# A change to a kernel

A Trainium2 kernel in raw Bass. Each change is traced through the code before it is run; then its result is given, and at the end why.

## The inputs

From the reference program:

~~~python
kernel_name = 'mk_early_fusion_embed_d1_tok_img512_r4_c27e4c'
~~~

The reference program's inputs, by name, type and shape:

~~~text
x: float32 [64, 3, 224, 224]
x_txt: int32 [64, 77]
L0_tok_W: float32 [128, 2352]
L0_tok_b: float32 [128]
L0_tok_class_token: float32 [1, 128]
L0_tok_pos_embed: float32 [65, 128]
L0_txt_p: float32 [1]
L0_attn_Wl: float32 [16, 128, 128]
L0_attn_bl: float32 [16, 128]
L0_attn_Wq: float32 [16, 128, 32]
L0_attn_Wk: float32 [16, 128, 32]
L0_attn_Wv: float32 [16, 128, 32]
L0_attn_Wo: float32 [128, 512]
L0_attn_bo: float32 [128]
L0_ffn_gate_w: float32 [16, 128]
L0_ffn_re_w1: float32 [16, 128, 512]
L0_ffn_re_b1: float32 [16, 512]
L0_ffn_re_w2: float32 [16, 512, 128]
L0_ffn_re_b2: float32 [16, 128]
L0_ffn_se_w1: float32 [2, 128, 512]
L0_ffn_se_b1: float32 [2, 512]
L0_ffn_se_w2: float32 [2, 512, 128]
L0_ffn_se_b2: float32 [2, 128]
~~~

## The kernel

This version passes the check below. Parts that the changes do not touch are left out, as marked.

~~~python
import concourse.bass as bass
from concourse import mybir
from contextlib import ExitStack
F32 = mybir.dt.float32
BF16 = mybir.dt.bfloat16
I32 = mybir.dt.int32
U32 = mybir.dt.uint32
ALU = mybir.AluOpType
ACT = mybir.ActivationFunctionType
AX = mybir.AxisListType
IMAGES, CHANNELS, SIDE = 64, 3, 224
GRID, PATCH = 8, 28
D = 128
PATCHES = GRID * GRID
# ... lines 15 to 21 stand in the diff
MAIN = 128
TAIL = SEQ - MAIN
EXPERTS, SHARED, HIDDEN, TOPK = 16, 2, 512, 4
ALL_EXPERTS = EXPERTS + SHARED
FB = HIDDEN // 128
TILES = TOKENS // 128
PASS = 2 * 128
PASSES = -(-TOKENS // PASS)
PADDED = PASSES * PASS
DISPATCHED = PADDED // 128
STEPS = 6
SLOT_TILES = -(-(TOKENS * TOPK // 128 + EXPERTS) // STEPS) * STEPS
# ... lines 34 to 37 left out
ROW = D + 1
MASKED = -1e30
LN_EPS = 1e-5
TREE_LEVELS = 6
def build(nc, x, x_txt, tok_W, tok_b, tok_cls, tok_pos, txt_p, Wl, bl, Wq, Wk, Wv, Wo, bo,
          gate_w, re_w1, re_b1, re_w2, re_b2, se_w1, se_b1, se_w2, se_b2, out):
    ctx = ExitStack()
    with ctx:
        def sb(name, shape, dt=F32):
            return ctx.enter_context(nc.sbuf_tensor(name, shape, dt))
        def sem(name):
            return ctx.enter_context(nc.semaphore(name))
        bank = [ctx.enter_context(nc.psum_tensor(f"bank{i}", [128, 512], F32)) for i in range(8)]
        hT = sb("hT", [D, PADDED])
# ... lines 52 to 58 stand in the diff
        centre = sb("centre", [128, 128])
        mean_of = sb("mean_of", [128, 128])
        eps_col = sb("eps_col", [128, 1])
        posT = sb("posT", [D, 1 + PATCHES])
        patch_b = sb("patch_b", [D, 1])
        poly = sb("poly", [D, 1])
        qkv_w = sb("qkv_w", [D, 3, HEADS, HD])
        qkv_b = sb("qkv_b", [128, 3 * QUADS])
        woT = sb("woT", [128, QUADS, D])
        out_b = sb("out_b", [D, 1])
        head_rows = sb("head_rows", [128, QH])
        gate_wT = sb("gate_wT", [D, EXPERTS])
        b1T = sb("b1T", [128, ALL_EXPERTS * FB])
        b2_rows = sb("b2_rows", [ALL_EXPERTS, D])
# ... lines 73 to 79 stand in the diff
        wqkv_sb = region[:, o:o + HEADS * 3 * HD].rearrange("p (h c d) -> p h c d", h=HEADS, c=3)
        o += HEADS * 3 * HD
        wo_sb = region[:, o:o + HEADS * HD]
        assert o + HEADS * HD <= W_ELEMS
        tokens_in, patchw_in, attnw_in, ffnb_in = (sem(n) for n in ("tokens_in", "patchw_in", "attnw_in", "ffnb_in"))
        pool_const = sem("pool_const")
        dve_const = sem("dve_const")
        zero_rows = sem("zero_rows")
        setup_mm = sem("setup_mm")
        setup_ev = sem("setup_ev")
        fold_mm = sem("fold_mm")
        fold_ev = sem("fold_ev")
        passed = sem("passed")
# ... lines 93 to 106 stand in the diff
        posc = sb("posc", [D, 2])
        def setup_loads(sp):
            sp.dma_start(tok_i[:, :], x_txt).then_inc(tokens_in, 16)
            sp.dma_start(p_row[:, :], txt_p.rearrange("(a n) -> a n", a=1)).then_inc(tokens_in, 16)
            sp.dma_start(w_raw, tok_W).then_inc(patchw_in, 16)
# ... lines 112 to 118 stand in the diff
            wo_sets = wo_sb.rearrange("p (c e a n) -> p c a e n", c=2, a=2, e=2)
            wo_quads = Wo.rearrange("p (c a e n) -> p c a e n", c=2, a=2, e=2)
# ... lines 121 to 123 left out
            sp.dma_start(bl_raw, bl).then_inc(attnw_in, 16)
            sp.dma_start(bo_col[:, :], bo.rearrange("(p a) -> p a", a=1)).then_inc(attnw_in, 16)
            sp.dma_start(gate_raw, gate_w).then_inc(ffnb_in, 16)
            sp.dma_start(b1_raw[0:EXPERTS * FB, :], re_b1.rearrange("e (f p) -> (e f) p", p=128)).then_inc(ffnb_in, 16)
            sp.dma_start(b1_raw[EXPERTS * FB:ALL_EXPERTS * FB, :],
                         se_b1.rearrange("e (f p) -> (e f) p", p=128)).then_inc(ffnb_in, 16)
# ... lines 130 to 135 stand in the diff
                                    base=0, pattern=[[-1, 128]], channel_multiplier=1).then_inc(pool_const, 1)
            nc.gpsimd.memset(mean_of[:, :], 1.0 / D).then_inc(pool_const, 1)
            nc.gpsimd.memset(eps_col[:, :], LN_EPS).then_inc(pool_const, 1)
            pool.wait_ge(pool_const, 4)
# ... lines 140 to 170 stand in the diff
                                            wqkv_sb[:, 4 * j + k, :, :], start=True, stop=True)
                last.then_inc(fold_mm, 1)
# ... lines 173 to 179 stand in the diff
                    if c == 2:
                        g, q = 2 * (g // 2) + q // 2, 2 * (g % 2) + q % 2
                    last = nc.tensor.matmul(bank[5][32 * q:32 * q + 32, c * QUADS + g:c * QUADS + g + 1],
                                            wqkv_sb[:, h, c, :], blT[:, h:h + 1], start=True, stop=True)
            last.then_inc(fold_mm, 1)
            pe.wait_ge(fold_ev, QUADS + 2)
            for k in range(QUADS):
# ... lines 187 to 193 stand in the diff
            nc.vector.tensor_copy(poly_row[:, 1:2], p_row[:, :]).then_inc(dve_const, 1)
            n, done = 2, 2
            while n < D:
                dve.wait_ge(dve_const, done)
                nc.vector.tensor_tensor(poly_row[:, n:n + 1], poly_row[:, n // 2:n // 2 + 1],
                                        poly_row[:, n // 2:n // 2 + 1], ALU.mult).then_inc(dve_pow, 1)
                dve.wait_ge(dve_pow, done - 1)
                nc.vector.tensor_scalar(poly_row[:, n + 1:2 * n], poly_row[:, 1:n], poly_row[:, n:n + 1], None,
                                        ALU.mult).then_inc(dve_const, 1)
                n, done = 2 * n, done + 1
            dve.wait_ge(patchw_in, 64)
            nc.vector.tensor_tensor(clsT_src, cls_raw, pos_raw[0:1, :], ALU.mult).then_inc(dve_const, 1)
            nc.vector.memset(head_rows[:, :], 0.0).then_inc(dve_const, 1)
# ... lines 207 to 226 stand in the diff
                dve.wait_ge(fold_mm, j + 1)
                nc.vector.tensor_copy(qkv_w[:, :, QH * j:QH * j + QH, :],
                                      bank[j][:, 0:QH * 96].rearrange("p (h c d) -> p c h d", h=QH, c=3)).then_inc(fold_ev, 1)
            dve.wait_ge(fold_mm, QUADS + 1)
            nc.vector.tensor_copy(woT[:, :, :], bank[4][:, :].rearrange("p (k d) -> p k d", k=QUADS)).then_inc(fold_ev, 1)
            dve.wait_ge(fold_mm, QUADS + 2)
# ... lines 233 to 239 stand in the diff
        def carve(n, parts=128):
            a = work[0:parts, wk[0]:wk[0] + n]
            wk[0] += n
# ... lines 243 to 247 left out
        step = carve(TEXT, IMAGES)
# ... lines 249 to 256 left out
        HALF = 4
        TURNS_1 = IMAGES // (2 * HALF)
# ... lines 259 to 261 left out
        tree_bc = xT[0:TEXT, 0:IMAGES * TEXT].bitcast(BF16).rearrange("p (k b t) -> p k b t", k=2, t=TEXT)
# ... lines 263 to 273 left out
        def tree_rows_dve(dve):
            n = [0]
            def link(ins):
                n[0] += 1
                ins.then_inc(tree_row, 1)
# ... lines 279 to 283 left out
            link(nc.vector.tensor_scalar(step, push, 2.0, -1.0, ALU.mult, ALU.add))
            link(nc.vector.memset(qlen[:, 0:1], 2.0))
            link(nc.vector.tensor_tensor_scan(qlen[:, 1:], step[:, 1:], ones_row[:, 1:], 2.0, ALU.add, ALU.max))
# ... lines 287 to 302 left out
            assert n[0] == TREE_ROW, n[0]
        TREE_ROW = 21
        def tree_sp(sp):
# ... lines 306 to 308 left out
            for k in range(2):
                src = tree_dram[k:k + 1, :, :].rearrange("k b t -> k (b t)").to_broadcast([TEXT, IMAGES * TEXT])
                sp.dma_start(xT[0:TEXT, 0:IMAGES * TEXT].bitcast(BF16)[:, k * IMAGES * TEXT:(k + 1) * IMAGES * TEXT],
                             src).then_inc(tree_in, 16)
# ... lines 313 to 318 stand in the diff
            last.then_inc(tree_colmm, 1)
            pe.wait_ge(tree_col, 2)
            with pe.Fori(0, TURNS_1) as i:
                patch_piece(pe, i, 0)
                for lv in range(TREE_LEVELS):
                    w = 2 << lv
                    lo, hi = (0, TEXT + w) if lv < TREE_LEVELS - 1 else (TEXT, TEXT + w)
                    for u in range(2):
                        if lv == 0:
                            pe.wait_ge(tree_start[u], 3 * (i + 1))
                            pe.wait_ge(tree_h[u], i + 1)
                        else:
                            pe.wait_ge(tree_ev[u], i * 11 + 2 * lv)
                            pe.wait_ge(tree_pw[u], i * 5 + lv)
                        for b in range(HALF):
                            last = nc.tensor.matmul(bank[2 * u][0:TEXT, b * (hi - lo):(b + 1) * (hi - lo)],
                                                    par_t[u][:, b, 0:TEXT], seq_t[u][:, b, lo:hi], start=True, stop=True)
                        if lv < TREE_LEVELS - 1:
                            for b in range(HALF):
# ... lines 338 to 345 stand in the diff
                        last = nc.tensor.matmul(bank[2 * u + 1][:, b * TEXT:(b + 1) * TEXT], seq_t[u][:, b, TEXT:TEXT + D],
                                                identb[0:TEXT, 0:TEXT], start=True, stop=True)
                    last.then_inc(tree_mm[u], 1)
        hT_img = hT[:, 0:TOKENS].rearrange("p (b s) -> p b s", s=SEQ)
        def tree_dve(dve):
# ... lines 351 to 354 left out
            dve.wait_ge(tree_col, 1)
            nc.vector.tensor_copy(lr_cols, tree_cols[:, 2:4, :].rearrange("p k b -> p b k")).then_inc(tree_col, 1)
# ... lines 357 to 365 stand in the diff
                for u in range(2):
                    b0 = i * (2 * HALF) + u * HALF
# ... lines 368 to 374 left out
                for lv in range(TREE_LEVELS):
                    w = 2 << lv
                    for u in range(2):
                        dve.wait_ge(tree_mm[u], i * 7 + lv + 1)
                        if lv < TREE_LEVELS - 1:
                            src = bank[2 * u][0:TEXT, 0:HALF * (TEXT + w)].rearrange("p (b c) -> p b c", b=HALF)
                            nc.vector.tensor_copy(seq_t[u][:, :, 0:TEXT], src[:, :, 0:TEXT]).then_inc(tree_ev[u], 1)
                            nc.vector.tensor_copy(seq_t[u][:, :, TEXT + w:TEXT + 2 * w],
                                                  src[:, :, TEXT:TEXT + w]).then_inc(tree_ev[u], 1)
# ... lines 384 to 392 stand in the diff
                if more:
                    spread_x(nc.vector, dve, i, PIECES + 2)
# ... lines 395 to 399 left out
                                            posc[:, 1:2], None, ALU.mult).then_inc(tree_h[u], 1)
            with dve.Fori(0, TURNS_1 - 1) as i:
# ... lines 402 to 408 stand in the diff
                for lv in range(TREE_LEVELS - 1):
                    for u in range(2):
# ... lines 411 to 420 stand in the diff
            turn(TURNS_1 - 1, False)
        CHUNKS = IMAGES // CHUNK_IMAGES
        assert CHUNKS // 2 == TURNS_1
        CP = CHUNK_IMAGES * PATCHES
# ... lines 425 to 475 stand in the diff
            dve.sem_inc(patch_ev[0], 1)
            dve.sem_inc(patch_ev[1], 1)
            nc.vector.tensor_copy(hT_img[:, :, 0:1].rearrange("p b s -> p (b s)"),
                                  posc[:, 0:1].to_broadcast([D, IMAGES])).then_inc(cls_done, 1)
        def patch_out(dve, i, u):
            dve.wait_ge(piece_mm, i * PIECES + (RING + (u + 1) * (PIECES // 2)))
            nc.vector.scalar_tensor_tensor(
                hT_img[:, bass.ds(i * (2 * CHUNK_IMAGES) + u * CHUNK_IMAGES, CHUNK_IMAGES), 1:1 + PATCHES],
                bank[4 + u][:, 0:CP].rearrange("p (b t) -> p b t", b=CHUNK_IMAGES), patch_b[:, :],
                posT[:, 1:1 + PATCHES].unsqueeze(1).to_broadcast([D, CHUNK_IMAGES, PATCHES]),
# ... lines 486 to 489 left out
        fill = region[:, 0:FT * ROW].rearrange("p (j c) -> p j c", c=ROW)
        fill_ready, fill_out = sem("fill_ready"), sem("fill_out")
        SPARE = 128 * FT
        def fill_pool(pool):
            pool.wait_ge(piece_mm, RING + PIECES * TURNS_1)
            nc.gpsimd.memset(fill, 0.0).then_inc(fill_ready, 1)
            pool.wait_ge(fill_ready, 1)
            nc.gpsimd.iota(fill.bitcast(I32)[:, :, D], pattern=[[1, FT]], base=ASSIGNED,
# ... lines 498 to 505 left out
        UNITS = -(-TOKENS // LW)
        LGROUPS = 4
        PER = UNITS // LGROUPS
        norm_sems = [sem(f"ln_{n}") for n in ("centred", "copied", "squared", "var", "sd", "rs", "spread", "done")]
        class Norm:
            def __init__(self, index):
                self.units, self.groups = index * UNITS, index * LGROUPS
                self.over = self.units + UNITS
                self.centred, self.copied, self.squared, self.var, self.sd, self.rs, self.spread, self.done = norm_sems
                self.sq = [work[:, u * LW:(u + 1) * LW] for u in range(3)]
                self.sdev = work[:, 3 * LW:3 * LW + TILES]
                self.rstd = work[:, 3 * LW + TILES:3 * LW + 2 * TILES]
            def cols(self, k):
                return slice(k * LW, min(k * LW + LW, TOKENS))
# ... lines 520 to 544 left out
            def pe_spread(self, pe, c):
                pe.wait_ge(self.rs, self.groups + c + 1)
                for k in self.group(c):
                    if k >= 2:
                        pe.wait_ge(self.done, self.units + k - 1)
# ... lines 550 to 559 left out
            def act(self, act):
                for c in range(LGROUPS):
                    for k in self.group(c):
                        act.wait_ge(self.centred, self.units + k + 1)
                        n = len(self.tiles(k)) * 128
                        nc.scalar.copy(xT[:, self.cols(k)], bank[k % 2][:, 0:n]).then_inc(self.copied, 1)
# ... lines 566 to 575 left out
            def dve(self, dve):
                for c in range(LGROUPS):
# ... lines 578 to 580 left out
                    for k in self.group(c):
                        dve.wait_ge(self.spread, self.units + k + 1)
                        x = xT[:, self.cols(k)]
                        nc.vector.tensor_tensor(x, x, bank[(3, 7)[k % 2]][:, 0:len(self.tiles(k)) * 128], ALU.mult).then_inc(self.done, 1)
        norm1 = Norm(0)
        norm2 = Norm(1)
        assert LGROUPS * PER == UNITS
        wk[0] = 0
# ... lines 589 to 592 left out
        v_main = [carve(HEADS * HD) for _ in range(2)]
        v_tail = carve(QUADS * HD)
        v_own = carve(HEADS * HD).rearrange("p (r j d) -> p r j d", r=SETS, j=OWN)
        nmax, rsum, rinv = (carve(HEADS) for _ in range(3))
# ... lines 597 to 601 left out
        q_tail = carve(HEADS * BLOCK).rearrange("p (g h s) -> p g h s", g=QUADS, h=QH)
        parity = carve(2)
        assert wk[0] <= 9600, wk[0]
        QZ_AT = W_ELEMS - HEADS * SEQ - 2 * QUADS * MAIN
        k_own = region[:, QZ_AT:QZ_AT + 2 * QUADS * MAIN].rearrange("p (g e s) -> p g e s", g=QUADS, e=2)
        probsT = region[:, W_ELEMS - HEADS * SEQ:].rearrange("p (r j s) -> p r j s", r=SETS, j=OWN)
# ... lines 608 to 611 left out
        pad_ready = sem("pad_ready")
# ... lines 613 to 621 left out
        def at(i, u, per, c):
# ... lines 623 to 632 stand in the diff
            pool.wait_ge(mask_ready, 2)
# ... lines 634 to 641 left out
        def qk_fill(pe, u, j):
            for k in range(3 * j, min(3 * j + 3, 8)):
                c, g = divmod(k, QUADS)
                last = nc.tensor.matmul(bank[6 + j % 2][:, (k - 3 * j) * SEQ:(k - 3 * j + 1) * SEQ],
                                        qkv_w[:, c, QH * g:QH * g + QH, :], xs[:, u, 0:SEQ], start=True, stop=True)
# ... lines 647 to 654 left out
        def st_fill(pe, u):
            for p in range(2):
                nc.tensor.matmul(bank[6 + p][:, 0:2 * SEQ], identb[:, :], mask_tail[:, :, :], start=True, stop=False)
                for k in range(2):
                    for a in range(2):
                        last = nc.tensor.matmul(bank[6 + p][64 * a:64 * a + 64, k * SEQ:(k + 1) * SEQ],
                                                q_tail[:, 2 * p + a, 2 * k:2 * k + 2, :],
                                                qk[u][:, QUADS + 2 * p + a, :], start=False, stop=(k == 1))
# ... lines 663 to 665 left out
        def s_fill(pe, u):
            for g in range(QUADS):
# ... lines 668 to 677 left out
        def attn_pe(pe):
            pe.wait_ge(mask_dma, MASK_DMA)
            pe.wait_ge(fold_ev, FOLD_EV)
# ... lines 681 to 688 left out
            pe.wait_ge(pad_ready, PADS)
# ... lines 690 to 705 left out
            with pe.Fori(0, IMAGES // 2) as i:
                for u in range(2):
                    w = 1 - u
                    def t_fill(r):
                        if r < SETS - 1:
                            pe.wait_ge(norm_done, at(i, u, HEADS - OWN, OWN * r + OWN))
# ... lines 712 to 739 left out
                    settle(pe)
                    f_tail_fill()
                    pe.wait_ge(qk_ev, at(i, u, 3, 6))
                    settle(pe)
# ... lines 744 to 749 left out
                    settle(pe)
# ... lines 751 to 761 left out
                    settle(pe)
# ... lines 763 to 771 left out
                                                start=(r == 0), stop=(r == SETS - 1))
# ... lines 773 to 779 stand in the diff
            def spread(u):
                nc.gpsimd.tensor_tensor(q_tail[:, :, :, 0:TAIL],
                                        qk[u][:, 0:QUADS, MAIN:SEQ].unsqueeze(2).to_broadcast([128, QUADS, QH, TAIL]),
                                        head_rows[:, :].unsqueeze(1).unsqueeze(3).to_broadcast([128, QUADS, QH, TAIL]), ALU.mult).then_inc(qt_ready, 1)
            def own_keys(u):
                for e in range(2):
                    nc.gpsimd.tensor_scalar(k_own[:, :, e, :], qk[u][:, QUADS:, 0:MAIN], parity[:, e:e + 1], 0.0,
# ... lines 787 to 795 left out
            def norm(r):
                for j in range(OWN):
# ... lines 798 to 803 stand in the diff
            nc.gpsimd.memset(xs[:, :, SEQ:], 0.0).then_inc(pad_ready, 1)
            nc.gpsimd.memset(q_tail[:, :, :, TAIL:], 0.0).then_inc(pad_ready, 1)
            nc.gpsimd.memset(probsT_t[:, :, 0:MAIN], 0.0).then_inc(pad_ready, 1)
            nc.gpsimd.memset(probs_t[:, :, SEQ:], 0.0).then_inc(pad_ready, 1)
            pool.wait_ge(dve_const, SETUP_ROWS)
            nc.gpsimd.tensor_tensor(parity, head_rows[:, 0:2], head_rows[:, 2:4], ALU.add).then_inc(pad_ready, 1)
            pool.wait_ge(pad_ready, PADS)
# ... lines 811 to 820 left out
            with pool.Fori(0, IMAGES // 2) as i:
                for u in range(2):
                    w = 1 - u
                    pool.wait_ge(rinv_done, at(i, u, 4, 1))
                    settle(pool)
                    norm(0)
                    pool.wait_ge(qk_ev, at(i, u, 3, 3 + 2))
                    settle(pool)
                    spread(w)
                    pool.wait_ge(rinv_done, at(i, u, 4, 2))
                    settle(pool)
                    norm(1)
                    pool.wait_ge(rinv_done, at(i, u, 4, 3))
                    settle(pool)
                    norm(2)
                    pool.wait_ge(qk_ev, at(i, u, 3, 3 + 3))
                    settle(pool)
                    own_keys(w)
                    pool.wait_ge(v_mm, at(i, u, 2, 2 + 2))
                    settle(pool)
                    stage(w, bass.ds(i * (2 * SEQ) + (u + 3) * SEQ, SEQ))
                    pool.wait_ge(v_ev, at(i, u, 2, 2 + 2))
                    settle(pool)
                    own_values()
                    pool.wait_ge(rinvt_done, at(i, u, 1, 2))
                    settle(pool)
                    norm_tail()
        def attn_act(act):
            def v_evac(u):
                nc.scalar.copy(v_main[u], bank[7][:, :]).then_inc(v_ev, 1)
            def v_tail_evac():
                nc.scalar.copy(v_tail, bank[6][:, 0:SETS * HD]).then_inc(v_ev, 1)
# ... lines 853 to 861 left out
            act.wait_ge(pad_ready, PADS)
# ... lines 863 to 889 left out
        def attn_dve(dve):
# ... lines 891 to 910 left out
            def image(i, u, first):
# ... lines 912 to 916 left out
                def inverse(r):
                    dve.wait_ge(exp_done, at(i, u, HEADS, OWN * r + OWN))
# ... lines 919 to 974 left out
        def weights_sp(sp):
            sp.wait_ge(piece_mm, RING + PIECES * TURNS_1)
            sp.wait_ge(fold_mm, QUADS + 3)
# ... lines 978 to 988 left out
        wk[0] = 9600 - KEEP
# ... lines 990 to 996 left out
        before = carve(64).bitcast(BF16)
        ones_b = carve(64).bitcast(BF16)
        assert wk[0] <= 9600, wk[0]
        wk[0] = 0
# ... lines 1001 to 1023 left out
        def norm2_gate_pe(pe):
            t = 0
            def logits_of(c):
                nonlocal t
                pe.wait_ge(norm2.done, norm2.units + (c + 1) * PER)
                while t < min(2 * (c + 1) * PER, TILES):
                    j, n = divmod(t, GB)
                    ins = nc.tensor.matmul(bank[4 + j][:, n * EXPERTS:(n + 1) * EXPERTS],
                                           xT[:, t * 128:(t + 1) * 128], gate_wT[:, :], start=True, stop=True)
                    t += 1
                    if t % GB == 0 or t == TILES:
                        ins.then_inc(gate_mm, 1)
# ... lines 1036 to 1072 left out
        def gate_dve(dve):
            n = [0]
            def link(ins):
                n[0] += 1
                ins.then_inc(gate_v, 1)
# ... lines 1078 to 1158 left out
        wk[0] = 0
# ... lines 1160 to 1169 left out
        def shared_act(act):
            act.wait_ge(gate_done, 1)
            with act.Fori(0, PASSES // 2) as i:
                for v in range(2):
                    act.wait_ge(sh_mm, i * (2 * HIDDENS) + (v + 1) * HIDDENS)
                    nc.scalar.copy(x_pass[v], xT[:, bass.ds(i * (2 * PASS) + v * PASS, PASS)]).then_inc(pass_in, 1)
                    for e in range(SHARED):
                        for k in range(FB):
                            act.wait_ge(sh_mm, i * (2 * HIDDENS) + (v * HIDDENS + e * FB + k + 1 + 2 * HIDDENS))
                            if k == 0:
                                act.wait_ge(sh_out, i * (2 * SHARED) + (v * SHARED + e + 1))
                            nc.scalar.activation(act_s[e][:, k, :], bank[k][:, 0:PASS], ACT.Gelu,
                                                 bias=b1T[:, (EXPERTS + e) * FB + k:(EXPERTS + e) * FB + k + 1]).then_inc(sh_act, 1)
        def shared_pe(pe):
            pe.wait_ge(early_w, EARLY_W)
            with pe.Fori(0, PASSES // 2) as i:
                for v in range(2):
                    pe.wait_ge(pass_in, i * 2 + v + 1)
                    for a in range(2):
                        pe.wait_ge(send_row[a], i * 6 + (3 * v + 3))
                        nc.tensor.transpose(bank[6 + a][:, 0:128], x_pass[v][:, a * 128:(a + 1) * 128], ident[:, :]).then_inc(turn_mm[a], 1)
                    for e in range(SHARED):
                        for k in range(FB):
                            pe.wait_ge(sh_act, i * (2 * HIDDENS) + (v * HIDDENS + e * FB + k + 1))
# ... lines 1194 to 1196 left out
                    for e in range(SHARED):
                        for k in range(FB):
                            pe.wait_ge(sh_act, i * (2 * HIDDENS) + (v * HIDDENS + e * FB + k + 1 + FB))
# ... lines 1200 to 1202 left out
        def shared_dve(dve):
            dve.sem_inc(sh_mm, 2 * HIDDENS)
            dve.sem_inc(sh_act, FB)
# ... lines 1206 to 1209 left out
            def turn(i, first):
                for v in range(2):
                    for a in range(2):
# ... lines 1213 to 1216 left out
                        nc.vector.tensor_copy(send[a][:, :, 0:D], bank[6 + a][:, 0:128].unsqueeze(1).to_broadcast([128, TOPK, D])).then_inc(send_row[a], 1)
                        nc.vector.tensor_copy(send[a].bitcast(I32)[:, :, D:ROW].rearrange("p k c -> p c k"), row_of[:, tile, :]).then_inc(send_row[a], 1)
# ... lines 1219 to 1270 left out
        def routed_pe(pe):
            def turn(c, got):
                pe.wait_ge(slot_in[c % STEPS], got)
                nc.tensor.transpose(bank[c % 2][:, 0:128], slot_x[c % STEPS][:, 0:D], ident[:, :]).then_inc(turned, 1)
# ... lines 1275 to 1284 left out
            with pe.Fori(0, TURNS) as i:
                for u in range(STEPS):
# ... lines 1287 to 1290 left out
                    pe.wait_ge(r_act, i * (STEPS * FB) + (u * FB + FB))
                    hidden(u + 1)
                    pe.wait_ge(r_ev, i * STEPS + u + 1)
                    for k in range(FB):
                        pe.wait_ge(r_act, i * (STEPS * FB) + (u * FB + k + 1 + FB))
# ... lines 1296 to 1306 left out
        def routed_dve(dve):
            dve.sem_inc(r_act, FB)
# ... lines 1309 to 1314 left out
            def output_of(r):
                nc.vector.tensor_copy(y_row[r], bank[4 + r % 2][:, 0:D]).then_inc(r_ev, 1)
# ... lines 1317 to 1322 left out
            def steps(i, first):
                for u in range(STEPS):
# ... lines 1325 to 1333 left out
                    nc.vector.tensor_copy(y_to[u], slot_x[u].bitcast(U32)[:, D:ROW]).then_inc(to_ready, 1)
# ... lines 1335 to 1348 left out
        ZR, OR = 3, 4
# ... lines 1350 to 1359 left out
        def final_pe(pe):
# ... lines 1361 to 1368 left out
            pe.wait_ge(r_act, FB * (SLOT_TILES + 1))
# ... lines 1370 to 1381 left out
        def final_act(act):
            act.wait_ge(comb_const, 2)
            for j in range(CGROUPS):
# ... lines 1385 to 1388 left out
                nc.scalar.copy(combT[j % 2][0:EXPERTS, 0:m], bank[2 + j % 2][0:EXPERTS, 0:m]).then_inc(comb_ev, 1)
        y_step = sem("y_step")
        def final_dve(dve):
# ... lines 1392 to 1396 left out
            done = 0
            for j in range(CGROUPS):
# ... lines 1399 to 1402 left out
                for k in range(TOPK):
                    if k:
                        dve.wait_ge(y_step, done)
                    for t in group(j):
# ... lines 1407 to 1409 left out
                        ins = nc.vector.scalar_tensor_tensor(o, z_in[j % ZR][:, a, k, :], top_w[:, t, k:k + 1], base, ALU.mult, ALU.add)
                        if k < TOPK - 1:
                            ins.then_inc(y_step, 1)
                            done += 1
                ins.then_inc(y_add, 1)
# ... lines 1415 to 1432 left out
                sp.wait_ge(y_out[r], 16 * (-(-(CGROUPS - r) // OR)))
        block = ctx.enter_context(nc.Block())
# ... lines 1435 to 1450 stand in the diff
            gate_pool(pool)
# ... lines 1452 to 1465 left out
        def _(dve):
            setup_dve_rows(dve)
# ... lines 1468 to 1473 stand in the diff
            norm2.dve(dve)
# ... lines 1475 to 1480 left out
        def _(pe):
            setup_pe(pe)
            tree_pe(pe)
            for u in range(2):
# ... lines 1485 to 1490 stand in the diff
            norm2_gate_pe(pe)
# ... lines 1492 to 1499 left out
def kernel(**inputs):
# ... lines 1501 to 1510 left out
    args.append(nc.dram_tensor("out_0_dram", (IMAGES, SEQ, D), _mybir.dt.float32, kind="ExternalOutput").ap())
# ... lines 1512 to 1514 left out
~~~

## The check

Each version is built for the chip and then run in the instruction-level simulator with its race detector on. The run must end, and the outputs must be finite and agree with the reference within bounds. A version can fail by a data race, a semaphore race, a deadlock, NaN or inf, wrong values, a read of memory that it has not written, or a refusal by the build. The simulator fills memory that was never written with NaN and refuses most reads of bytes that still belong to an earlier tile.

## Change 1, to the kernel above

~~~diff
--- before.py
+++ after.py
@@ -15,7 +15,8 @@
 TEXT = 77
 SEQ = 1 + PATCHES + TEXT
 TOKENS = IMAGES * SEQ
-ROWS = CHANNELS * PATCH
+STRIP = 32
+PATCH_STEPS = CHANNELS * PATCH * PATCH // (4 * PATCH)
 END_TOKEN = 2
 HEADS, HD = 16, 32
 QUADS, QH = 4, 4
@@ -52,7 +53,7 @@
         xT = sb("xT", [D, TOKENS + 3 * SEQ])
         EW = 2 * HIDDEN + FB
         W_ELEMS = ALL_EXPERTS * EW
-        patch_wT = xT[:, 5000:5000 + PATCH * D].rearrange("r (k d) -> r k d", k=PATCH)
+        patch_wT = xT[:, 5000:5000 + PATCH_STEPS * D].rearrange("r (k d) -> r k d", k=PATCH_STEPS)
         region = sb("region", [128, W_ELEMS])
         ident = sb("ident", [128, 128])
         identb = sb("identb", [128, 128], BF16)
@@ -73,7 +74,7 @@
         work = sb("work", [128, 9600])
         CHUNK_IMAGES = 4
         XT = CHUNK_IMAGES * GRID * SIDE
-        x_tile = [region[0:ROWS, u * XT:(u + 1) * XT] for u in range(2)]
+        x_tile = [region[0:CHANNELS * STRIP, u * XT:(u + 1) * XT] for u in range(2)]
         o = 2 * XT
         wl_sb = region[:, o:o + HEADS * D].rearrange("p (h i) -> p h i", h=HEADS)
         o += HEADS * D
@@ -93,14 +94,16 @@
         def settle(eng):
             eng.sem_inc(passed, 1)
         w_raw = hT[:, 0:CHANNELS * PATCH * PATCH]
-        small = hT[:, 2400:2400 + 1024]
+        w_over = hT[:, CHANNELS * PATCH * PATCH:CHANNELS * PATCH * PATCH + 128]
+        small = hT[:, 2560:2560 + 384]
         pos_raw = small[0:1 + PATCHES, 0:128]
         cls_raw = small[0:1, 128:256]
-        bl_raw = small[0:HEADS, 256:384]
-        gate_raw = small[0:EXPERTS, 384:512]
-        b1_raw = small[0:ALL_EXPERTS * FB, 512:640]
-        blT = small[:, 768:784]
-        clsT_src = small[0:1, 800:928]
+        clsT_src = small[0:1, 256:384]
+        late = work[:, 9600 - 400:9600]
+        bl_raw = late[0:HEADS, 0:128]
+        gate_raw = late[0:EXPERTS, 128:256]
+        b1_raw = late[0:ALL_EXPERTS * FB, 256:384]
+        blT = late[:, 384:400]
         bo_col = sb("bo_col", [D, 1])
         p_row = sb("p_row", [1, 1])
         poly_row = sb("poly_row", [1, D])
@@ -112,7 +115,7 @@
             sp.dma_start(pos_raw, tok_pos).then_inc(patchw_in, 16)
             sp.dma_start(cls_raw, tok_cls).then_inc(patchw_in, 16)
             sp.dma_start(patch_b[:, :], tok_b.rearrange("(p a) -> p a", a=1)).then_inc(patchw_in, 16)
-            patch_first_sp(sp)
+        def fold_loads(sp):
             sp.dma_start(wl_sb, Wl.rearrange("h o i -> o h i")).then_inc(attnw_in, 16)
             for c, w in enumerate((Wq, Wk, Wv)):
                 sp.dma_start(wqkv_sb[:, :, c, :], w.rearrange("h i d -> i h d")).then_inc(attnw_in, 16)
@@ -130,6 +133,10 @@
             sp.dma_start(b2_rows[0:EXPERTS, :], re_b2).then_inc(ffnb_in, 16)
             sp.dma_start(b2_rows[EXPERTS:ALL_EXPERTS, :], se_b2).then_inc(ffnb_in, 16)
         def setup_pool(pool):
+            nc.gpsimd.memset(w_over, 0.0).then_inc(zero_rows, 1)
+            pool.wait_ge(zero_rows, 1)
+            nc.gpsimd.memset(x_tile[0], 0.0).then_inc(zero_rows, 1)
+            pool.wait_ge(zero_rows, 2)
             nc.gpsimd.memset(ident[:, :], 0.0).then_inc(pool_const, 1)
             pool.wait_ge(pool_const, 1)
             nc.gpsimd.affine_select(out=ident[:, :], in_=ident[:, :], compare_op=ALU.not_equal, fill=1.0,
@@ -140,31 +147,32 @@
             nc.gpsimd.tensor_copy(identb[:, :], ident[:, :]).then_inc(pool_const, 1)
             nc.gpsimd.tensor_tensor(centre[:, :], ident[:, :], mean_of[:, :], ALU.subtract).then_inc(pool_const, 1)
             pool.wait_ge(pool_const, POOL_CONST)
-            nc.gpsimd.memset(xT[64:128, 5000:5000 + PATCH * D], 0.0).then_inc(zero_rows, 1)
-            pool.wait_ge(zero_rows, 1)
-            for n in range(RING - 1):
-                nc.gpsimd.memset(xk_at[n][64:128, :], 0.0).then_inc(zero_rows, 1)
-                pool.wait_ge(zero_rows, n + 2)
+            nc.gpsimd.memset(x_tile[1], 0.0).then_inc(zero_rows, 1)
+            pool.wait_ge(zero_rows, 3)
         POOL_CONST = 6
-        W_BANKS = PATCH // 4
+        W_BANKS = -(-PATCH_STEPS // 4)
         def setup_pe(pe):
             pe.wait_ge(pool_const, POOL_CONST)
             pe.wait_ge(patchw_in, 64)
-            wv = w_raw.rearrange("p (r c) -> p c r", c=PATCH)
+            pe.wait_ge(zero_rows, 1)
             for j in range(W_BANKS):
-                for k in range(4):
-                    last = nc.tensor.transpose(bank[j][0:ROWS, k * 128:(k + 1) * 128], wv[:, 4 * j + k, :], ident[:, :])
+                for k in range(min(4, PATCH_STEPS - 4 * j)):
+                    step = 4 * j + k
+                    for q in range(4):
+                        lo = q * PATCH * PATCH + step if q < 3 else step // 7 * PATCH * PATCH + PATCH_STEPS + step % 7
+                        last = nc.tensor.matmul(bank[j][q * STRIP:(q + 1) * STRIP, k * 128:(k + 1) * 128],
+                                                hT[:, lo:lo + (STRIP - 1) * PATCH + 1:PATCH], ident[:, :], start=True, stop=True)
                 last.then_inc(setup_mm, 1)
             pe.wait_ge(dve_const, SETUP_ROWS)
             nc.tensor.transpose(bank[7][:, 0:65], pos_raw, ident[0:65, 0:65])
             nc.tensor.transpose(bank[7][:, 65:66], clsT_src, ident[0:1, 0:1])
-            nc.tensor.transpose(bank[7][:, 66:67], poly_row[:, :], ident[0:1, 0:1])
+            nc.tensor.transpose(bank[7][:, 66:67], poly_row[:, :], ident[0:1, 0:1]).then_inc(setup_mm, 1)
+        def fold_pe(pe):
             pe.wait_ge(attnw_in, 160)
             nc.tensor.transpose(bank[7][:, 68:84], bl_raw, ident[0:HEADS, 0:HEADS])
             pe.wait_ge(ffnb_in, 80)
             nc.tensor.transpose(bank[7][:, 84:100], gate_raw, ident[0:EXPERTS, 0:EXPERTS])
             nc.tensor.transpose(bank[7][:, 100:172], b1_raw, ident[0:ALL_EXPERTS * FB, 0:ALL_EXPERTS * FB]).then_inc(setup_mm, 1)
-            pe.wait_ge(setup_ev, W_BANKS)
             for j in range(QUADS):
                 for k in range(QH):
                     last = nc.tensor.matmul(bank[j][:, k * 96:(k + 1) * 96], wl_sb[:, 4 * j + k, :],
@@ -173,7 +181,7 @@
             for k in range(QUADS):
                 last = nc.tensor.transpose(bank[4][:, k * 128:(k + 1) * 128], wo_sb[:, k * 128:(k + 1) * 128], ident[:, :])
             last.then_inc(fold_mm, 1)
-            pe.wait_ge(setup_ev, W_BANKS + 1)
+            pe.wait_ge(setup_ev, W_BANKS + 3)
             for c in range(3):
                 for h in range(HEADS):
                     g, q = divmod(h, QH)
@@ -187,7 +195,7 @@
                 last = nc.tensor.matmul(bank[6][:, 0:1], woT[:, k, :], qkv_b[:, 2 * QUADS + k:2 * QUADS + k + 1],
                                         start=(k == 0), stop=(k == QUADS - 1))
             last.then_inc(fold_mm, 1)
-        SETUP_ROWS = 16
+        SETUP_ROWS = 15
         def setup_dve_rows(dve):
             dve.wait_ge(tokens_in, 32)
             nc.vector.memset(poly_row[:, 0:1], 1.0).then_inc(dve_const, 1)
@@ -207,20 +215,22 @@
             dve.wait_ge(dve_const, done + 2)
             for h in range(QH):
                 nc.vector.memset(head_rows[32 * h:32 * h + 32, h:h + 1], 1.0).then_inc(dve_const, 1)
-            nc.vector.memset(xT[:, TOKENS:], 0.0).then_inc(dve_const, 1)
             nc.vector.memset(hT[:, TOKENS:], 0.0).then_inc(dve_const, 1)
-            assert done + 4 + QH == SETUP_ROWS, done
+            assert done + 3 + QH == SETUP_ROWS, done
         dve_pow = sem("dve_pow")
         def setup_dve(dve):
             dve.wait_ge(zero_rows, 1)
             for j in range(W_BANKS):
                 dve.wait_ge(setup_mm, j + 1)
-                nc.vector.tensor_copy(patch_wT[0:ROWS, 4 * j:4 * j + 4, :],
-                                      bank[j][0:ROWS, :].rearrange("p (k d) -> p k d", k=4)).then_inc(setup_ev, 1)
+                n = min(4, PATCH_STEPS - 4 * j)
+                nc.vector.tensor_copy(patch_wT[:, 4 * j:4 * j + n, :],
+                                      bank[j][:, 0:n * 128].rearrange("p (k d) -> p k d", k=n)).then_inc(setup_ev, 1)
             dve.wait_ge(setup_mm, W_BANKS + 1)
-            nc.vector.tensor_copy(blT, bank[7][:, 68:84]).then_inc(setup_ev, 1)
             nc.vector.tensor_copy(posT[:, :], bank[7][:, 0:65]).then_inc(setup_ev, 1)
             nc.vector.tensor_copy(posc[:, :], bank[7][:, 65:67]).then_inc(setup_ev, 1)
+        def fold_dve(dve):
+            dve.wait_ge(setup_mm, W_BANKS + 2)
+            nc.vector.tensor_copy(blT, bank[7][:, 68:84]).then_inc(setup_ev, 1)
             nc.vector.tensor_copy(gate_wT[:, :], bank[7][:, 84:100]).then_inc(setup_ev, 1)
             nc.vector.tensor_copy(b1T[:, :], bank[7][:, 100:172]).then_inc(setup_ev, 1)
             for j in range(QUADS):
@@ -233,7 +243,7 @@
             nc.vector.tensor_copy(qkv_b[:, :], bank[5][:, 0:3 * QUADS]).then_inc(fold_ev, 1)
             dve.wait_ge(fold_mm, QUADS + 3)
             nc.vector.tensor_tensor(out_b[:, :], bank[6][:, 0:1], bo_col[:, :], ALU.add).then_inc(fold_ev, 1)
-        SETUP_EV = W_BANKS + 5
+        SETUP_EV = W_BANKS + 2
         FOLD_EV = QUADS + 3
         tok_i = sb("tok_i", [IMAGES, TEXT], I32)
         wk = [0]
@@ -313,6 +323,7 @@
         def tree_pe(pe):
             pe.wait_ge(pool_const, POOL_CONST)
             pe.wait_ge(tree_row, TREE_ROW)
+            pe.wait_ge(setup_ev, SETUP_EV)
             for k in range(4):
                 last = nc.tensor.transpose(bank[0][0:TEXT, k * IMAGES:(k + 1) * IMAGES], tree_rows[:, k, :],
                                            ident[0:IMAGES, 0:IMAGES])
@@ -338,8 +349,8 @@
                                 last = nc.tensor.matmul(bank[2 * u + 1][0:TEXT, b * TEXT:(b + 1) * TEXT],
                                                         seq_t[u][:, b, 0:TEXT], par_t[u][:, b, 0:TEXT], start=True, stop=True)
                         last.then_inc(tree_mm[u], 1)
-                    patch_piece(pe, i, lv + 1)
-                patch_piece(pe, i, TREE_LEVELS + 1)
+                    if lv < TREE_LEVELS - 1:
+                        patch_piece(pe, i, lv + 1)
                 for u in range(2):
                     pe.wait_ge(tree_ev[u], i * 11 + 11)
                     for b in range(HALF):
@@ -357,9 +368,7 @@
             dve.wait_ge(tree_col, 2)
             dve.wait_ge(tree_in, 32)
             dve.wait_ge(setup_ev, SETUP_EV)
-            dve.wait_ge(fold_ev, FOLD_EV)
             patch_dve(dve)
-            dve.wait_ge(zero_rows, RING)
             for p in (0, 2):
                 spread_x(nc.vector, dve, 0, p)
             def turn(i, more):
@@ -384,9 +393,9 @@
                         else:
                             src = bank[2 * u][0:TEXT, 0:HALF * w].rearrange("p (b c) -> p b c", b=HALF)
                             nc.vector.tensor_copy(seq_t[u][:, :, TEXT + w:TEXT + 2 * w], src).then_inc(tree_ev[u], 1)
-                    if lv in (0, 2):
-                        spread_x(nc.vector, dve, i, 4 + lv)
-                    if lv == 4:
+                    if lv == 0:
+                        spread_x(nc.vector, dve, i, 4)
+                    if lv == 3:
                         patch_out(dve, i, 0)
                         if more:
                             spread_x(nc.vector, dve, i, PIECES)
@@ -402,7 +411,6 @@
                 turn(i, True)
             turn(TURNS_1 - 1, False)
         def tree_act(act):
-            act.wait_ge(zero_rows, RING + 1)
             for p in (1, 3):
                 spread_x(nc.scalar, act, 0, p)
             def turn(i, more):
@@ -411,10 +419,11 @@
                         act.wait_ge(tree_mm[u], i * 7 + lv + 1)
                         nc.scalar.copy(par_t[u][:, :, 0:TEXT],
                                        bank[2 * u + 1][0:TEXT, 0:HALF * TEXT].rearrange("p (b t) -> p b t", b=HALF)).then_inc(tree_pw[u], 1)
-                    if lv in (1, 3):
-                        spread_x(nc.scalar, act, i, 4 + lv)
+                    if lv == 1:
+                        spread_x(nc.scalar, act, i, 5)
+                    if lv == 4 and more:
+                        spread_x(nc.scalar, act, i, PIECES + 1)
                 if more:
-                    spread_x(nc.scalar, act, i, PIECES + 1)
                     spread_x(nc.scalar, act, i, PIECES + 3)
             with act.Fori(0, TURNS_1 - 1) as i:
                 turn(i, True)
@@ -425,51 +434,77 @@
         x_in = [sem(f"x_in{u}") for u in range(2)]
         patch_ev = [sem(f"patch_ev{u}") for u in range(2)]
         x_v = x.rearrange("b c (g r) w -> b c r g w", r=PATCH)
-        PIECES = 8
-        KP = 2 * PATCH // PIECES
+        KP = 7
+        HALF_PIECES = PATCH_STEPS // KP
+        PIECES = 2 * HALF_PIECES
         RING = 4
-        xk_at = (work[:, wk[0]:wk[0] + KP * CP], work[:, wk[0] + KP * CP:wk[0] + 2 * KP * CP],
-                 work[:, wk[0] + 2 * KP * CP:wk[0] + 3 * KP * CP], region[:, 2 * XT:2 * XT + KP * CP])
+        XK = KP * CP
+        xk_at = (work[:, wk[0]:wk[0] + XK], work[:, wk[0] + XK:wk[0] + 2 * XK], work[:, wk[0] + 2 * XK:wk[0] + 3 * XK],
+                 xT[:, 5000 + PATCH_STEPS * D:5000 + PATCH_STEPS * D + XK])
         x_k = [a.rearrange("r (k n) -> r k n", k=KP) for a in xk_at]
-        assert wk[0] + 3 * KP * CP <= 9600
-        xk_dve, xk_act, piece_mm = sem("xk_dve"), sem("xk_act"), sem("piece_mm")
+        assert wk[0] + 3 * XK <= 9600 - 400
+        xk_dve, xk_act, xk_pool, piece_mm = sem("xk_dve"), sem("xk_act"), sem("xk_pool"), sem("piece_mm")
+        def piece_free(eng, i, p):
+            eng.wait_ge(x_in[p % PIECES // HALF_PIECES], (i + p // PIECES + 1) * (16 * CHANNELS * CHUNK_IMAGES))
+            eng.wait_ge(piece_mm, i * PIECES + (p + 1))
         def spread_x(engine, eng, i, p):
             n = p % PIECES
-            u, k = divmod(n * KP, PATCH)
-            turn = i + p // PIECES
-            eng.wait_ge(x_in[u], (turn + 1) * (16 * CHANNELS * CHUNK_IMAGES))
-            eng.wait_ge(piece_mm, i * PIECES + (p + 1))
-            xv = x_tile[u].rearrange("r (n k) -> r k n", k=PATCH)[:, k:k + KP, :]
+            u, c = divmod(n, HALF_PIECES)
+            piece_free(eng, i, p)
+            xv = x_tile[u].rearrange("r (n k) -> r k n", k=PATCH)[:, c * KP:(c + 1) * KP, :]
             if n % 2 == 0:
-                engine.tensor_copy(x_k[n % RING][0:ROWS, :, :], xv).then_inc(xk_dve, 1)
+                engine.tensor_copy(x_k[n % RING][0:CHANNELS * STRIP, :, :], xv).then_inc(xk_dve, 1)
             else:
-                engine.copy(x_k[n % RING][0:ROWS, :, :], xv).then_inc(xk_act, 1)
+                engine.copy(x_k[n % RING][0:CHANNELS * STRIP, :, :], xv).then_inc(xk_act, 1)
+        def patch_pool(pool):
+            def last_strip(i, p):
+                n = p % PIECES
+                u, c = divmod(n, HALF_PIECES)
+                piece_free(pool, i, p)
+                settle(pool)
+                xv = x_tile[u].rearrange("r (n k) -> r k n", k=PATCH)[c * STRIP:(c + 1) * STRIP, PATCH_STEPS:PATCH, :]
+                nc.gpsimd.tensor_copy(x_k[n % RING][CHANNELS * STRIP:, :, :], xv).then_inc(xk_pool, 1)
+                pool.wait_ge(xk_pool, i * PIECES + (p + 1))
+                settle(pool)
+            for p in range(RING):
+                last_strip(0, p)
+            with pool.Fori(0, TURNS_1 - 1) as i:
+                for p in range(RING, RING + PIECES):
+                    last_strip(i, p)
+            for p in range(RING, PIECES):
+                last_strip(TURNS_1 - 1, p)
         def load_x(sp, u, b0):
             for b in range(CHUNK_IMAGES):
                 for c in range(CHANNELS):
-                    sp.dma_start(x_tile[u][c * PATCH:(c + 1) * PATCH, b * GRID * SIDE:(b + 1) * GRID * SIDE],
+                    sp.dma_start(x_tile[u][c * STRIP:c * STRIP + PATCH, b * GRID * SIDE:(b + 1) * GRID * SIDE],
                                  x_v[bass.ds(b0 + b, 1), c, :, :, :]).then_inc(x_in[u], 16)
-        def patch_first_sp(sp):
-            for u in range(2):
-                load_x(sp, u, u * CHUNK_IMAGES)
+        def patch_first_sp(sp, u):
+            sp.wait_ge(zero_rows, u + 2)
+            load_x(sp, u, u * CHUNK_IMAGES)
         def patch_sp(sp):
             with sp.Fori(1, CHUNKS // 2) as i:
                 for u in range(2):
-                    sp.wait_ge(xk_dve, i * 4 + (2 * u - 2))
-                    sp.wait_ge(xk_act, i * 4 + (2 * u - 2))
+                    sp.wait_ge(xk_dve, i * 3 + (u - 1))
+                    settle(sp)
+                    sp.wait_ge(xk_act, i * 3 + (2 * u - 2))
+                    settle(sp)
+                    sp.wait_ge(xk_pool, i * PIECES + (HALF_PIECES * u - HALF_PIECES))
+                    settle(sp)
                     load_x(sp, u, i * (2 * CHUNK_IMAGES) + u * CHUNK_IMAGES)
         def patch_piece(pe, i, n):
-            u, k0 = divmod(n * KP, PATCH)
+            u, c = divmod(n, HALF_PIECES)
             if n % 2 == 0:
-                pe.wait_ge(xk_dve, i * (PIECES // 2) + (n // 2 + 1))
+                pe.wait_ge(xk_dve, i * HALF_PIECES + (n // 2 + 1))
             else:
-                pe.wait_ge(xk_act, i * (PIECES // 2) + (n // 2 + 1))
-            if k0 == 0:
+                pe.wait_ge(xk_act, i * HALF_PIECES + (n // 2 + 1))
+            pe.wait_ge(xk_pool, i * PIECES + (n + 1))
+            settle(pe)
+            if c == 0:
                 pe.wait_ge(patch_ev[u], i + 1)
                 settle(pe)
             for k in range(KP):
-                ins = nc.tensor.matmul(bank[4 + u][:, 0:CP], patch_wT[:, k0 + k, :], x_k[n % RING][:, k, :],
-                                       start=(k0 + k == 0), stop=(k0 + k == PATCH - 1))
+                ins = nc.tensor.matmul(bank[4 + u][:, 0:CP], patch_wT[:, c * KP + k, :], x_k[n % RING][:, k, :],
+                                       start=(c == 0 and k == 0), stop=(c == HALF_PIECES - 1 and k == KP - 1))
             ins.then_inc(piece_mm, 1)
         def patch_dve(dve):
             dve.sem_inc(piece_mm, RING)
@@ -623,10 +658,6 @@
             return i * (2 * per) + (u * per + c)
         def head_of(r, j):
             return QH * (2 * (r // 2) + j // 2) + 2 * (r % 2) + j % 2
-        def zero_last_pool(pool):
-            pool.wait_ge(fold_mm, QUADS + 3)
-            nc.gpsimd.memset(xk_at[RING - 1][64:128, :], 0.0).then_inc(zero_rows, 1)
-            pool.wait_ge(zero_rows, RING + 1)
         def attn_masks_pool(pool):
             nc.gpsimd.memset(mask_main[:, :, :], 0.0).then_inc(mask_ready, 1)
             nc.gpsimd.memset(mask_tail[:, :, :], 0.0).then_inc(mask_ready, 1)
@@ -773,7 +804,7 @@
                     last.then_inc(o_mm, 1)
                     pe.wait_ge(normt_done, at(i, u, 4, 4 + 4))
                     tt_fill(pe)
-        PADS = 5
+        PADS = 6
         def attn_pool(pool):
             def stage(u, at_col):
                 nc.gpsimd.tensor_copy(xs[:, u, 0:SEQ], xT[:, at_col]).then_inc(xs_ready, 1)
@@ -798,6 +829,7 @@
                     n = OWN * r + j
                     p = probs[r][:, j * MAIN:(j + 1) * MAIN]
                     nc.gpsimd.tensor_scalar(p, p, rinv[:, n:n + 1], 0.0, ALU.mult, ALU.add).then_inc(norm_done, 1)
+            nc.gpsimd.memset(xT[:, TOKENS:], 0.0).then_inc(pad_ready, 1)
             pool.wait_ge(norm1.done, norm1.over)
             stage(0, slice(0, SEQ))
             stage(1, slice(SEQ, 2 * SEQ))
@@ -1435,16 +1467,19 @@
         @block.sync
         def _(sp):
             setup_loads(sp)
+            patch_first_sp(sp, 0)
             tree_sp(sp)
+            patch_first_sp(sp, 1)
             patch_sp(sp)
+            fold_loads(sp)
             weights_sp(sp)
             routed_sp(sp)
             final_sp(sp)
         @block.gpsimd
         def _(pool):
             setup_pool(pool)
-            zero_last_pool(pool)
             attn_masks_pool(pool)
+            patch_pool(pool)
             fill_pool(pool)
             norm1.pool(pool)
             attn_pool(pool)
@@ -1468,6 +1503,7 @@
             tree_rows_dve(dve)
             setup_dve(dve)
             tree_dve(dve)
+            fold_dve(dve)
             dve.wait_ge(cls_done, 1)
             norm1.dve(dve)
             attn_dve(dve)
@@ -1485,6 +1521,8 @@
                 pe.wait_ge(tree_h[u], IMAGES // (2 * HALF) + 1)
                 pe.wait_ge(patch_ev[u], CHUNKS // 2 + 1)
             pe.wait_ge(cls_done, 1)
+            fold_pe(pe)
+            pe.wait_ge(fold_ev, FOLD_EV)
             norm1.pe(pe)
             attn_pe(pe)
             pe.wait_ge(resid, IMAGES + 1)
~~~

### Trace

1. The hunks in order, facts only.
 - Constants: `STRIP = 32`; `PATCH_STEPS` = 3*28*28/(4*28) = 21. `ROWS` goes.
 - `patch_wT` is `xT` columns 5000 to 7688, read as 21 steps of 128.
 - `x_tile[u]` is `region[0:96, ...]`, with 32 rows per channel.
 - `w_over` is `hT` 2352:2480. `small` moves to 2560:2944. `late` is `work` 9200:9600.
 - The fold loads move to `fold_loads`, and the first patch loads move to the block.
 - `setup_pool`: memsets of `w_over`, `x_tile[0]`, `x_tile[1]` on `zero_rows` 1, 2, 3.
 - `setup_pe`: transposes become strided matmuls into banks 0 to 5 (`W_BANKS` = 6). `fold_pe` is split off.
 - `SETUP_ROWS` 15. `setup_dve`/`fold_dve` are split; `SETUP_EV` = 8.
 - `tree_pe` waits for `setup_ev`; pieces 1 to 5 follow levels 0 to 4. DVE and ACT spreads are rescheduled.
 - `KP` = 7, `HALF_PIECES` = 3, `PIECES` = 6, `RING` = 4, `XK` = 7*256 = 1792; new `xk_pool`, `piece_free`, `patch_pool`.
 - `zero_last_pool` goes. `PADS` 6, with the `xT` tail memset moved to `attn_pool`. The block calls are reordered.

2. Weight matmuls. `hT[:, lo:lo + (STRIP - 1) * PATCH + 1:PATCH]` spans 869 columns and picks 32. The largest start for q < 3 is 1568+20, ending at 2456, inside `w_over` (end 2480). For q = 3, step 20, lo = 2*784+21+6 = 1595, ending at 2463. PE waits `zero_rows` 1 and `patchw_in` 64, so these bytes are written. Output partitions 0, 32, 64, 96 are column-tile starts that the Trainium skill's tensor engine page allows. Step 20 alone fills bank 5, and DVE copies n = 1 from it. Closed.

3. Setup counts. `setup_mm` goes 1 to 6 for the banks, 7 after the position transposes, 8 after the fold transposes. DVE waits 7 then 8. `setup_ev` is 6+2 = 8 = `SETUP_EV`; `fold_pe` waits 6+3 = 9, the `blT` copy. `done` starts at 2 with n = 2 and rises for n = 2 to 64, ending at 8; 8+3+4 = 15. Closed.

4. Is there a cycle at the start? `patch_first_sp(sp, 0)` needs `zero_rows` 2 and the second needs 3, both from `setup_pool`, whose waits are on its own work. Pool then waits for `x_in` 192 and `piece_mm` 1; `dve.sem_inc(piece_mm, RING)` gives the latter from `patch_dve`. No wait in that chain points back to Pool's strip copies. Closed.

5. Space and operands. `xk_at[3]` runs 7688 to 9480; `xT` holds 64*142 + 3*142 = 9514 columns. The `xT[:, TOKENS:]` memset, from 9088, overlaps it, but Pool issues it after `fill_pool`, which waits for `piece_mm` 4+6*8 = 52, meaning all pieces are done. `x_tile` rows 28 to 31 of each strip come from the memset before the loads. The strip copy goes from partitions 32c to 96 on GpSimd, both SBUF. Closed.

6. Do the reloads of `x_tile` respect readers? For i = 1, u = 0 the waits are `xk_dve` 2 (pieces 0, 2), `xk_act` 1 (piece 1) and `xk_pool` 3 (pieces 0 to 2). For u = 1 they are 3, 3 and 6, which cover pieces 3, 4, 5. Closed.

7. Do the ring slots respect readers? The slot is `x_k[n % RING]` with `n = p % PIECES`. Formerly `PIECES` was 8, a multiple of 4. Now n runs 0..5, so the slots of consecutive pieces are 0,1,2,3,0,1 and then again 0,1,2,3,0,1. Piece 6 has n = 0 and takes slot 0, which piece 4 used last; piece 7 takes slot 1, used last by piece 5. The reuse distance is 2 there, not 4.

8. What does the guard ask? `piece_free` waits `piece_mm` >= `i * PIECES + (p + 1)`. The semaphore starts at 4, so piece 6 of turn 0 waits for 7: three pieces, 0, 1 and 2, are finished. Piece 4's matmuls raise it from 8 to 9. The guard therefore lets slot 0 be rewritten before piece 4 is read. Within a turn the guard does hold: piece 4 waits for 5, meaning piece 0 is finished.

9. Could other waits close it on DVE? In `tree_dve` at `lv == 3` DVE has waited for `tree_mm[u]` of level 3, then `patch_out(dve, i, 0)` waits for `piece_mm` 4+3 = 7, then `spread_x(nc.vector, dve, i, PIECES)` writes slot 0. PE issues `patch_piece(pe, i, lv + 1)`, that is piece 4, after the level 3 matmuls, whose increments were already seen. Nothing DVE waited on comes after piece 4's matmuls. The other wait, `x_in[0]` >= 384, is the reload of step 6, gated only on spreads of pieces 0 to 2. So DVE writes `x_k[0][0:96]` while PE may be reading the same columns for piece 4.

10. Pool and ACT. `last_strip(i, 6)` has the same guard of 7; Pool's earlier `last_strip(i, 5)` waited only for 6. Its write to `x_k[0][96:128]` is unordered with piece 4's read too. ACT's `spread_x(nc.scalar, act, i, PIECES + 1)` at `lv == 4` waits for `piece_mm` 8 (pieces 0 to 3) and level 4's `tree_mm`, while piece 5 is issued after those matmuls. The same holds in slot 1. A middle turn i = 3 repeats it: piece 6 waits for 25, while piece 4 of that turn gives 27. The last turn has `more` false, so it has no such spread; there p = 4, 5 reuse slots 0 and 1 after pieces 0 and 1.

11. Does the reader protect itself? `patch_piece` 4 waits `xk_dve` >= 3 and `xk_pool` >= 5. These are lower bounds; a later spread of piece 6 raising them further does not stop it. Had the overwrite landed first, the matmul would use the next turn's values with no complaint from a wait.

12. Omitted lines around the second `patch_out` and the mask storage are unseen, but program order puts the piece 6 spread at level 3, before the last-level work, so they cannot order it after piece 4.

13. The certain fault is the ring of four slots under six pieces per turn: slots 0 and 1 are rewritten with a guard two pieces short. The unordered pair exists on every schedule from turn 0 on. The setup before it closes, so the race detector should report the writes of piece 6 or 7 against PE's reads of piece 4 or 5. Wrong values would be the consequence if the detector let it by. The forecast is a data race in SBUF.

Verdict before the run: it fails with a data race (chance of passing: 4 in 100).

### Result

The version failed with a data race.

~~~text
RaceCondition: Single-core race (core 0)
WRITE(work) without proper synchronization with prior op READ(work) which is PE instruction #184, but this WRITE is only synchronized with PE instructions through #144.
Prior Instruction I-4042 :  PE Matmult out=[dt.float32@bank5_set:[[512, 128], [1, 256]]] in=[dt.float32@work_set+2534:[[9600, 128], [1, 256]], dt.float32@xT_set+5896:[[9514, 128], [1, 128]]] start_tensor_calc=False stop_tensor_calc=False tile_size=(128, 128) tile_position=(0, 0) 
Current Instruction I-585 :  PL TensorCopy out=[dt.float32@work_set+924134:[[9600, 32], [1, 1792]]] in=[dt.float32@region_set+21:[[18504, 32], [1, 7], [28, 256]]]  update:S[xk_pool]++1
~~~

## Trying a fix

Steps 7, 8 and 10 found this: 2534 is slot 0 (924134 = 96*9600 + 2534); `bank5` with `xT` 5896 = 5000 + 7*128 is piece 4's first matmul, #184. Pool's `region_set+21` write is piece 6's strip, synchronized only through #144.

~~~diff
--- before.py
+++ after.py
@@ -447,5 +447,6 @@
         def piece_free(eng, i, p):
             eng.wait_ge(x_in[p % PIECES // HALF_PIECES], (i + p // PIECES + 1) * (16 * CHANNELS * CHUNK_IMAGES))
-            eng.wait_ge(piece_mm, i * PIECES + (p + 1))
+            reach = PIECES % RING if p >= PIECES and p % PIECES < PIECES % RING else RING
+            eng.wait_ge(piece_mm, i * PIECES + (p + 1 + RING - reach))
         def spread_x(engine, eng, i, p):
             n = p % PIECES
~~~

Pieces 6 and 7 now wait for `piece_mm` 9 and 10, hence for pieces 4 and 5, on DVE, ACT and Pool alike. PE issues those pieces after levels 3 and 4, without needing pieces 6 or 7, so no cycle appears. Other slots keep their guard. The main risk is a second fault hidden so far, such as the mask storage in left-out lines, now that Pool writes the masks before the fold. Chance of passing: 73 in 100.

The patched version passed the check.

The message bears out that piece 6 was let in without being ordered after piece 4's read, on a guard two pieces short; for piece 7 the code gives the same; the patched version was not run on a chip. The patch cures the fault: waits of 9 and 10 are what pieces 4 and 5 post. It holds back piece 6 until piece 4 is read and piece 7 until piece 5 is read, and keeps four slots. By the rule below, a ring of three slots, which divides six, would also make the old guard reach far enough. The forecast's mask risk rested on left-out lines; no fault showed there.

## Why change 1 failed

The rule, from the code: with the semaphore started at `RING`, a wait for `i * PIECES + (p + 1)` covers the pieces up to p - RING. That piece is the slot's last user for every p, across the turn boundary too, only if `RING` divides `PIECES`. Before the change `PIECES` was 8, which protected the same guard.

The result could be wrong on a chip too (not run): the Trainium skill's architecture page calls unsynchronised concurrent access to one memory a real hazard, and piece 4 could read the next turn's pixels.

The trace in hindsight. Steps 7 and 8 decided it, and step 10 names the very pair in the message. Step 12 rested on left-out lines; the message settles it for Pool's copy. The message does not report the DVE write of piece 6 or the ACT write of piece 7; the patched version keeps both writes, and since `piece_free` is shared, the longer wait orders all three writers.

To carry over. When a change alters the number of pieces per turn, check that a slot index taken as piece-modulo-turn, then modulo the ring, still has the ring dividing the turn. Otherwise recount the reuse wait across the turn boundary, not only within a turn.
